# A change to a kernel

A Trainium2 kernel in Tile for eight cores. Each change is traced through the code before it is run; then its result is given, and at the end why.

## The inputs

From the reference program:

~~~python
kernel_name = 'mk_conv_preact_d2_conv_nchw384_34d6cf'
~~~

The reference program's inputs, by name, type and shape, before any split over the cores:

~~~text
x: bfloat16 [8, 384, 64, 64]
L0_conv_Wq: bfloat16 [384, 384]
L0_conv_bq: bfloat16 [384]
L0_conv_Wk: bfloat16 [384, 384]
L0_conv_bk: bfloat16 [384]
L0_conv_Wv: bfloat16 [384, 384]
L0_conv_bv: bfloat16 [384]
L0_conv_Wfc: bfloat16 [384, 384]
L0_conv_bfc: bfloat16 [384]
L1_conv_fft_filter: bfloat16 [384, 8, 5]
L1_conv_w_in: bfloat16 [384, 384]
L1_conv_w_dw: bfloat16 [384, 1, 3, 3]
L1_conv_w_out: bfloat16 [384, 192]
~~~

## The kernel

This version passes the check below.

~~~python
import numpy as np
import ml_dtypes
import concourse.bass as bass
import concourse.tile as tile
from concourse import mybir
from concourse.libnrt import (
    PhysicalAddress,
    get_dma_mask_from_physical,
    logical_to_physical_core_id,
)
DT = mybir.dt
BF = DT.bfloat16
F32 = DT.float32
AF = mybir.ActivationFunctionType
OP = mybir.AluOpType
ENG = mybir.EngineType
NP_BF = ml_dtypes.bfloat16
C = 384
NPR = 8
LANDINGS = ((0, 1, 2, 3, 4), (5, 6, 7))
PIECES = (slice(0, 2), slice(2, 3))
N_ENGINES = 8
def input_shard_spec():
    return {"x": (("core_a", "core_b", "hbm"), None, None, None)}
def _tables():
    inv = 1.0 / 10000.0 ** (np.arange(0, 192, 2, dtype=np.float64) / 192.0)
    freq = np.repeat(inv, 2)
    sign = np.concatenate([-np.ones(96), np.ones(96)])
    p = np.arange(128)
    cos = np.zeros((128, 12, 192))
    sin = np.zeros((128, 12, 192))
    for pr in range(8):
        a = (8 * pr + p // 16)[:, None] * freq[None]
        cos[:, pr], sin[:, pr] = np.cos(a), np.sin(a) * sign
    for pc in range(4):
        a = (16 * pc + p % 16)[:, None] * freq[None]
        cos[:, 8 + pc], sin[:, 8 + pc] = np.cos(a), np.sin(a) * sign
    return cos.astype(NP_BF), sin.astype(NP_BF)
def _dft():
    y, x = np.meshgrid(np.arange(8), np.arange(8), indexing="ij")
    phi = np.zeros((64, 64))
    sel = np.zeros((64, 40))
    k = 0
    for u in range(8):
        for v in range(8):
            u2, v2 = (-u) % 8, (-v) % 8
            if (u2, v2) < (u, v):
                continue
            arg = 2 * np.pi * (u * y + v * x) / 8
            waves = [np.cos(arg)] if (u2, v2) == (u, v) else [np.cos(arg), np.sin(arg)]
            for wv in waves:
                phi[k] = (wv / np.linalg.norm(wv)).ravel()
                if v <= 4 and v2 <= 4:
                    sel[k, u * 5 + v] += 0.5
                    sel[k, u2 * 5 + v2] += 0.5
                elif v <= 4:
                    sel[k, u * 5 + v] = 1.0
                else:
                    sel[k, u2 * 5 + v2] = 1.0
                k += 1
    assert k == 64
    phi2 = np.zeros((128, 128))
    for pt in range(2):
        pix = (y * 16 + pt * 8 + x).ravel()
        phi2[pt * 64 : pt * 64 + 64, pix] = phi
    sel2 = np.concatenate([sel, sel], 0)
    return phi2, sel2
def kernel(tc, ins, outs):
    nc = tc.nc
    out = outs[0]
    cos_np, sin_np = _tables()
    phi2, sel2 = _dft()
    grp = np.arange(C) // 12
    gm = (grp[:, None] == grp[None, :]).astype(NP_BF)
    const = lambda a, n: nc.inline_tensor(np.ascontiguousarray(a), name=n)
    d_cos = const(cos_np, "c_cos")
    d_sin = const(sin_np, "c_sin")
    d_mats = const(np.concatenate([phi2.T, phi2, np.eye(128), np.tile(np.eye(64), (2, 1)),
                                   np.kron(np.eye(2), np.ones((64, 64)))], 1).astype(NP_BF), "c_mats")
    d_sel = const(sel2.T.astype(NP_BF), "c_sel")
    d_gm = const(gm.reshape(3, 128, C).transpose(1, 0, 2), "c_gm")
    ov = out.rearrange("b (t p) (c h) w -> c p b t (h w)", p=128, c=8)
    from contextlib import ExitStack
    with ExitStack() as es:
        P = lambda name, bufs, **kw: es.enter_context(tc.tile_pool(name=name, bufs=bufs, **kw))
        PSUM = bass.MemoryType.PSUM
        pers = P("pers", 1)
        psum = P("psum", 5, space=PSUM)
        nc.scalar.preload_act_table_set("natural_log_exp_and_others")
        xr = [pers.tile([128, 3, 512], BF, name=f"x_{i}") for i in range(NPR)]
        mats = pers.tile([128, 4 * 128 + 64], BF, name="mats")
        FWD, INV, IDN = (mats[:, i * 128 : (i + 1) * 128] for i in range(3))
        ID64 = mats[:, 384:448]
        HB = mats[:, 448:576]
        gmt = pers.tile([128, 3, C], BF, name="gmt")
        wT = {n: pers.tile([128, 3, C], BF, name=f"wT_{n}") for n in ("in", "out")}
        warmw = pers.tile([128, 128], BF, name="warmw")
        warmx = pers.tile([128, 512], BF, name="warmx")
        H = pers.tile([128, C], F32, name="H")
        D = pers.tile([128, 27, 64], BF, name="D")
        t2 = [pers.tile([128, 66, 66], BF, name=f"t2_{t}") for t in range(3)]
        sm = lambda n, w, d=F32: pers.tile([128, w] if isinstance(w, int) else [128, *w], d, name=n)
        def bank(dtype=F32):
            return psum.tile([128, 512 if dtype == F32 else 1024], dtype, name="bank", tag="bank")
        def warm(n, rhs=None):
            ps = bank()
            for _ in range(n):
                nc.tensor.matmul(ps[:], warmw[:], (warmx if rhs is None else rhs)[:, 0:512], start=True, stop=True)
        def group_affine(st, tag, n, eps=1e-5):
            parts = sm(f"parts_{tag}", (3, 3, 2), BF)
            rest = sm(f"rest_{tag}", (3, 2))
            nc.vector.tensor_copy(parts[:, :, 0], st[:])
            nc.vector.tensor_tensor(out=rest[:], in0=st[:], in1=parts[:, :, 0], op=OP.subtract)
            nc.vector.tensor_copy(parts[:, :, 1], rest[:])
            nc.vector.tensor_tensor(out=parts[:, :, 2], in0=rest[:], in1=parts[:, :, 1], op=OP.subtract)
            g = psum.tile([128, 3, 6], F32, name="bank", tag="bank")
            for mt in range(3):
                kts = [kt for kt in range(3) if abs(kt - mt) < 2]
                for kt in kts:
                    nc.tensor.matmul(g[:, mt, :], gmt[:, kt, mt * 128 : mt * 128 + 128],
                                     parts[:, kt].rearrange("p s v -> p (s v)"), start=(kt == kts[0]), stop=(kt == kts[-1]))
            warm(5)
            gs = sm(f"gs_{tag}", (3, 2))
            nc.vector.tensor_reduce(out=gs[:], in_=g[:].rearrange("p m (s v) -> p m v s", v=2), op=OP.add,
                                    axis=mybir.AxisListType.X)
            nc.vector.tensor_scalar(out=gs[:], in0=gs[:], scalar1=1.0 / (12 * n), scalar2=None, op0=OP.mult)
            var, rs, nb = sm(f"var_{tag}", 3), sm(f"rs_{tag}", 3), sm(f"nb_{tag}", 3)
            nc.vector.tensor_tensor(out=var[:], in0=gs[:, :, 0], in1=gs[:, :, 0], op=OP.mult)
            nc.vector.tensor_tensor(out=var[:], in0=gs[:, :, 1], in1=var[:], op=OP.subtract)
            nc.vector.tensor_scalar(out=var[:], in0=var[:], scalar1=0.0, scalar2=eps, op0=OP.max, op1=OP.add)
            nc.scalar.activation(out=var[:], in_=var[:], func=AF.Ln)
            nc.scalar.activation(out=rs[:], in_=var[:], func=AF.Exp, scale=-0.5)
            nc.vector.scalar_tensor_tensor(out=nb[:], in0=gs[:, :, 0], scalar=-1.0, in1=rs[:], op0=OP.mult, op1=OP.mult)
            return rs, nb
        def to_pairs(ap):
            return ap.rearrange("p a (y x) -> p y a x", x=16)
        def rows(ap):
            return ap.rearrange("p (y a x) -> p y a x", a=4, x=16)
        es.enter_context(tc.manual_schedule(engines={ENG.PE, ENG.Activation, ENG.DVE, ENG.Pool, ENG.SP}))
        with tc.tile_pool(name="ph1", bufs=1) as ph1, tc.tile_pool(name="tmp1", bufs=2) as tmp, \
             tc.tile_pool(name="psG", bufs=1, space=PSUM) as psG:
            ld = nc.sync.dma_start
            ldT = nc.sync.dma_start_transpose
            wsrc = {"k": "L0_conv_Wk", "v": "L0_conv_Wv", "q": "L0_conv_Wq", "fc": "L0_conv_Wfc"}
            for n in wsrc:
                wT[n] = ph1.tile([128, 3, C], BF, name=f"wT_{n}")
            xv = ins["x"].rearrange("b (t p) (c h) w -> b c p t (h w)", p=128, c=8)
            row = lambda n: ins[n].rearrange("(a c) -> a c", a=1)
            cos = ph1.tile([128, 12, 192], BF, name="cos")
            sin = ph1.tile([128, 12, 192], BF, name="sin")
            bpad = ph1.tile([128, 3, C], BF, name="bpad")
            nc.gpsimd.memset(warmw[:], 0.0)
            nc.gpsimd.memset(warmx[:], 0.0)
            nc.gpsimd.memset(bpad[:], 0.0)
            wo = ph1.tile([128, 3, 192], BF, name="wo")
            fil = ph1.tile([128, 3, 40], BF, name="fil")
            wdw = ph1.tile([128, 3, 9], BF, name="wdw")
            sel = ph1.tile([40, 128], BF, name="sel")
            bfc_b = ph1.tile([128, 3], BF, name="bfc_b")
            for i in range(NPR):
                ld(out=xr[i][:], in_=xv[0, i])
            ld(out=gmt[:], in_=d_gm[:])
            ldT(out=wT["k"][:], in_=ins[wsrc["k"]][:, :])
            ld(out=bpad[0:1, 0], in_=row("L0_conv_bk"))
            ld(out=bpad[0:1, 1], in_=row("L0_conv_bv"))
            ld(out=cos[:], in_=d_cos[:])
            ld(out=sin[:], in_=d_sin[:])
            ld(out=bpad[0:1, 2], in_=row("L0_conv_bq"))
            ldT(out=wT["q"][:], in_=ins[wsrc["q"]][:, :])
            ld(out=mats[:], in_=d_mats[:])
            def late_loads():
                ld(out=bfc_b[:], in_=ins["L0_conv_bfc"].rearrange("(t p) -> p t", p=128))
                fil_v = ins["L1_conv_fft_filter"].rearrange("(q t c) u v -> q c t (u v)", q=2, t=3)
                wdw_v = ins["L1_conv_w_dw"].rearrange("(q t c) o u v -> q c t (o u v)", q=2, t=3)
                for q in range(2):
                    ld(out=fil[64 * q : 64 * q + 64], in_=fil_v[q])
                    ld(out=wdw[64 * q : 64 * q + 64], in_=wdw_v[q])
                ld(out=sel[:], in_=d_sel[:])
                ld(out=wo[:], in_=ins["L1_conv_w_out"].rearrange("(o p) c -> p o c", p=128))
                ldT(out=wT["v"][:], in_=ins[wsrc["v"]][:, :])
                ldT(out=wT["fc"][:], in_=ins[wsrc["fc"]][:, :])
                ldT(out=wT["in"][:], in_=ins["L1_conv_w_in"][:, :])
            ones = ph1.tile([128, 128], BF, name="ones")
            nc.gpsimd.memset(ones[:], 0.0)
            nc.gpsimd.memset(ones[0:1, :], 1.0)
            eps6 = ph1.tile([128, 1], F32, name="eps6")
            nc.gpsimd.memset(eps6[:], 1e-6)
            xnt = [ph1.tile([128, 12, 144], BF, name=f"xnt_{i}") for i in range(3)]
            for x_ in xnt:
                nc.gpsimd.memset(x_[:, :, 128:129], 1.0)
            GS = [ph1.tile([128, 4, 128], BF, name=f"GS_{j}") for j in range(3)]
            for g_ in GS:
                nc.gpsimd.memset(g_[:, 3, :], 0.0)
            kvT = ph1.tile([128, 3, 128], BF, name="kvT")
            nc.gpsimd.memset(kvT[:], 0.0)
            act_copy = lambda o, i: nc.scalar.copy(out=o, in_=i)
            bst = ph1.tile([128, 2, NPR, 6], F32, name="bst")
            as1 = ph1.tile([128, 2, NPR], F32, name="as1")
            for i in range(NPR):
                for t in range(2):
                    nc.vector.bn_stats(out=bst[:, t, i], in_=xr[i][:, t])
                junk = tmp.tile([128, 512], BF, name="junk")
                nc.scalar.activation(out=junk[:], in_=xr[i][:, 2], func=AF.Copy, accum_out=as1[:, 0, i : i + 1])
                junk = tmp.tile([128, 512], BF, name="junk")
                nc.scalar.activation(out=junk[:], in_=xr[i][:, 2], func=AF.Square, accum_out=as1[:, 1, i : i + 1])
                if i >= 3:
                    warm(2, xr[i][:, 0])
            st1 = sm("st1", (3, 2))
            mv = sm("mv", (2, 2))
            for t in range(2):
                nc.vector.bn_aggr(out=mv[:, t], in_=bst[:, t].rearrange("p a b -> p (a b)"))
            nc.vector.tensor_copy(st1[:, 0:2, 0], mv[:, :, 0])
            nc.vector.tensor_tensor(out=st1[:, 0:2, 1], in0=mv[:, :, 0], in1=mv[:, :, 0], op=OP.mult)
            nc.vector.tensor_tensor(out=st1[:, 0:2, 1], in0=st1[:, 0:2, 1], in1=mv[:, :, 1], op=OP.add)
            nc.vector.tensor_reduce(out=st1[:, 2, :], in_=as1[:], op=OP.add, axis=mybir.AxisListType.X)
            nc.vector.tensor_scalar(out=st1[:, 2, :], in0=st1[:, 2, :], scalar1=1.0 / 4096, scalar2=None, op0=OP.mult)
            rs1, nb1 = group_affine(st1, "1", 1)
            xn = [ph1.tile([128, 1536], BF, name=f"xn_{i}") for i in range(NPR)]
            xnv = [x_[:].rearrange("p (t a k) -> p t a k", t=3, a=4) for x_ in xn]
            phv = [x_[:].rearrange("p (a j k) -> p j a k", j=3, a=4) for x_ in xn]
            def normalise(i):
                for t in range(3):
                    nc.vector.tensor_scalar(out=to_pairs(xnv[i][:, t]), in0=rows(xr[i][:, t]),
                                            scalar1=rs1[:, t : t + 1], scalar2=nb1[:, t : t + 1],
                                            op0=OP.mult, op1=OP.add)
            normalise(0)
            G = psG.tile([128, 3, 512], F32, name="G", tag="G")
            jobs = [(n[0], int(n[1])) for n in "k0 k1 q0 k2 k3 q1 k4 k5 q2 k6 q3 k7 q4 q5 q6 q7".split()]
            st = [dict() for _ in jobs]
            def project(s):
                n, i = jobs[s]
                raw = st[s]["raw"] = tmp.tile([128, 4, C], BF, name="raw", bufs=4)
                for a in range(4):
                    ps = bank()
                    for ct in range(3):
                        nc.tensor.matmul(ps[:, 0:C], xnv[i][:, ct, a, :], wT[n][:, ct], start=(ct == 0), stop=False)
                    nc.tensor.matmul(ps[:, 0:C], ones[:], bpad[:, 0 if n == "k" else 2], start=False, stop=True)
                    nc.scalar.activation(out=raw[:, a], in_=ps[:, 0:C], func=AF.Copy, scale=0.125 if n == "q" else 1.0)
            def rope_mult(s):
                n, i = jobs[s]
                raw = st[s]["raw"]
                p1 = st[s]["p1"] = tmp.tile([128, 4, C], BF, name="p1", bufs=4)
                p2 = st[s]["p2"] = tmp.tile([128, 4, C], BF, name="p2", bufs=2)
                tabs = lambda tb: (tb[:, i].unsqueeze(1).to_broadcast([128, 4, 192]), tb[:, 8:12])
                sp = lambda ap: ap.rearrange("p a (s c) -> p a s c", s=2)
                for z in range(2):
                    zs = slice(192 * z, 192 * z + 192)
                    nc.vector.tensor_tensor(out=p1[:, :, zs], in0=raw[:, :, zs], in1=tabs(cos)[z], op=OP.mult)
                    nc.gpsimd.tensor_tensor(out=sp(p2[:, :, zs]), in0=sp(raw[:, :, zs])[:, :, ::-1, :],
                                            in1=sp(tabs(sin)[z]), op=OP.mult)
            def rope_add(s):
                p1, p2 = st[s]["p1"], st[s]["p2"]
                nc.vector.tensor_tensor(out=p1[:], in0=p1[:], in1=p2[:], op=OP.add)
            def exp(s):
                e = st[s]["e"] = tmp.tile([128, 4, C], BF, name="e", bufs=2)
                nc.scalar.activation(out=e[:], in_=st[s]["p1"][:], func=AF.Exp)
            def elu(s):
                n, i = jobs[s]
                p1, e = st[s]["p1"], st[s]["e"]
                ph = st[s]["ph"] = tmp.tile([128, 4, C], BF, name="ph", bufs=2)
                nc.vector.tensor_scalar(out=p1[:], in0=p1[:], scalar1=1.0, scalar2=None, op0=OP.add)
                nc.vector.tensor_scalar(out=e[:], in0=e[:], scalar1=1.0, scalar2=None, op0=OP.min)
                nc.vector.tensor_tensor(out=ph[:], in0=p1[:], in1=e[:], op=OP.max)
                if n == "q":
                    ldT(out=xn[i][:].rearrange("p (b k) -> p b k", k=128), in_=ph[:].rearrange("p a c -> p (a c)"))
            def consume(s):
                n, i = jobs[s]
                if n == "q":
                    return
                ph = st[s]["ph"]
                xt = xnt[i % 3][:].rearrange("p (t a) k -> p a t k", t=3)
                for a in range(4):
                    for j in range(3):
                        nc.tensor.matmul(G[:, j, 0:387], ph[:, a, 128 * j : 128 * j + 128], xt[:, a, :, 0:129],
                                         start=(i == 0 and a == 0), stop=(i == NPR - 1 and a == 3))
            def token_major(s):
                n, i = jobs[s]
                if n == "k":
                    ldT(out=xnt[i % 3][:, :, 0:128], in_=xn[i][:])
            bfc = sm("bfc", 3)
            wod = ph1.tile([128, 3, 3, 2, 64], BF, name="wod")
            def late_weights():
                nc.gpsimd.tensor_copy(bfc[:], bfc_b[:])
                for d in range(2):
                    nc.gpsimd.tensor_copy(wod[:, :, :, d, :], wo[:].rearrange("p o (t c) -> p o t c", t=3))
                for o in range(3):
                    ldT(out=wT["out"][:, :, o * 128 : o * 128 + 128], in_=wod[:, o].rearrange("p t d c -> p (t d c)"))
                nc.gpsimd.tensor_tensor(
                    out=D[:], in0=ID64.unsqueeze(1).to_broadcast([128, 27, 64]),
                    in1=wdw[:].rearrange("p t k -> p (t k)").unsqueeze(2).to_broadcast([128, 27, 64]), op=OP.mult)
                pt = bank(BF)
                for t in range(3):
                    nc.tensor.transpose(pt[0:40, t * 128 : t * 128 + 128], fil[:, t], IDN)
                filT = ph1.tile([40, C], BF, name="filT")
                act_copy(filT[:], pt[0:40, 0:C])
                ps = bank()
                nc.tensor.matmul(ps[:, 0:C], sel[:], filT[:], start=True, stop=True)
                act_copy(H[:], ps[:, 0:C])
            def borders():
                for t in range(3):
                    nc.gpsimd.memset(t2[t][:, 0, :], 0.0)
                    nc.gpsimd.memset(t2[t][:, 65, :], 0.0)
                    nc.gpsimd.memset(t2[t][:, 1:65, 0:1], 0.0)
                    nc.gpsimd.memset(t2[t][:, 1:65, 65:66], 0.0)
            ksum = sm("ksum", 3)
            KSB = ph1.tile([128, 3, 128], BF, name="KSB")
            GT = [ph1.tile([128, 4, 128], BF, name=f"GT_{j}") for j in range(3)]
            MT = [ph1.tile([128, C], BF, name=f"MT_{j}") for j in range(3)]
            def kv_evacuate():
                for j in range(3):
                    src = G[:, j, 0:387].rearrange("p (t k) -> p t k", t=3)[:, :, 0:128]
                    if j == 1:
                        act_copy(GS[j][:, 0:3], src)
                    else:
                        nc.vector.tensor_copy(GS[j][:, 0:3], src)
                    nc.vector.tensor_copy(GS[j][:, 3, 0:1], G[:, j, 128:129])
                nc.vector.tensor_copy(ksum[:], G[:, :, 128])
                for j in range(3):
                    nc.vector.tensor_scalar(out=KSB[:, j], in0=HB, scalar1=ksum[:, j : j + 1], scalar2=None, op0=OP.mult)
            def kv_transpose():
                for j in range(3):
                    pt = bank(BF)
                    for t in range(4):
                        nc.tensor.transpose(pt[:, 128 * t : 128 * t + 128], GS[j][:, t], IDN)
                    act_copy(GT[j][:], pt[:, 0:512].rearrange("p (t d) -> p t d", t=4))
            def kv_project():
                ps = bank()
                for j in range(3):
                    for t in range(4):
                        w = wT["v"][:, t] if t < 3 else bpad[:, 1]
                        nc.tensor.matmul(ps[:, 128 * j : 128 * j + 128], w[:, 128 * j : 128 * j + 128], GT[j][:, t],
                                         start=(t == 0), stop=(t == 3))
                for h in range(2):
                    hs = slice(64 * h, 64 * h + 64)
                    nc.vector.tensor_copy(kvT[hs, :, hs], ps[hs, 0:C].rearrange("p (j d) -> p j d", j=3)[:, :, hs])
            def kv_out():
                for j in range(3):
                    ps = bank()
                    nc.tensor.matmul(ps[:, 0:C], kvT[:, j], wT["fc"][:, j], start=True, stop=True)
                    act_copy(MT[j][:], ps[:, 0:C])
            s12 = sm("s12", (3, 2, NPR))
            s1, s2 = s12[:, :, 0], s12[:, :, 1]
            us = [None] * NPR
            rr = [None] * NPR
            def norm(i):
                z = psG.tile([128, 3, 512], F32, name="G", tag="G")
                for j in range(3):
                    nc.tensor.matmul(z[:, j], KSB[:, j], phv[i][:, j], start=True, stop=True)
                ln = tmp.tile([128, 3, 512], F32, name="ln", bufs=1)
                nc.scalar.activation(out=ln[:], in_=z[:], func=AF.Ln, bias=eps6[:])
                rr[i] = tmp.tile([128, 3, 512], BF, name="r", bufs=3)
                nc.scalar.activation(out=rr[i][:], in_=ln[:], func=AF.Exp, scale=-1.0)
            def scale(i):
                us[i] = tmp.tile([128, 3, 512], BF, name="u", bufs=3)
                eng = nc.vector if i < 2 else nc.gpsimd
                eng.tensor_tensor(out=us[i][:].rearrange("p j (a k) -> p j a k", a=4), in0=phv[i],
                                        in1=rr[i][:].rearrange("p j (a k) -> p j a k", a=4), op=OP.mult)
            def fc(i):
                for o in range(3):
                    ps = bank()
                    for j in range(3):
                        nc.tensor.matmul(ps[:], MT[j][:, o * 128 : o * 128 + 128],
                                         us[i][:, j].rearrange("p (a y x) -> p y a x", a=4, x=16),
                                         start=(j == 0), stop=(j == 2))
                    nc.vector.scalar_tensor_tensor(out=xr[i][:, o], in0=ps[:], scalar=bfc[:, o : o + 1], in1=xr[i][:, o],
                                                   op0=OP.add, op1=OP.add, accum_out=s1[:, o, i : i + 1])
            def square(i):
                for o in range(3):
                    junk = tmp.tile([128, 512], BF, name="junk")
                    if o < (2 if i == NPR - 1 else 1):
                        nc.scalar.activation(out=junk[:], in_=xr[i][:, o], func=AF.Square, accum_out=s2[:, o, i : i + 1])
                    else:
                        nc.vector.scalar_tensor_tensor(out=junk[:], in0=xr[i][:, o], scalar=1.0, in1=xr[i][:, o],
                                                       op0=OP.mult, op1=OP.mult, accum_out=s2[:, o, i : i + 1])
            ns = len(jobs)
            at = lambda f, s: f(s) if 0 <= s < ns else None
            at8 = lambda f, s: f(s) if 0 <= s < NPR else None
            KV = jobs.index(("k", NPR - 1)) + 4
            for s in range(KV + NPR + 3):
                t = s - KV - 1
                if s < ns and jobs[s][0] == "k" and jobs[s][1] + 1 < NPR:
                    normalise(jobs[s][1] + 1)
                at(token_major, s - 2)
                if t == 0:
                    kv_transpose()
                at8(norm, t)
                if t == 0:
                    kv_project()
                at(rope_add, s - 2)
                at(exp, s - 2)
                at(rope_mult, s - 1)
                at(consume, s - 4)
                if s == KV:
                    kv_evacuate()
                if t == 0:
                    kv_out()
                at(project, s)
                at8(scale, t)
                i = t - 1 if t < 3 else t - 2 if t > 3 else -1
                at8(fc, i)
                at8(square, i)
                at(elu, s - 3)
                if s == 0:
                    late_loads()
                if s == 5:
                    late_weights()
                if s == KV - 2:
                    borders()
            st2 = sm("st2", (3, 2))
            nc.vector.tensor_reduce(out=st2[:], in_=s12[:], op=OP.add, axis=mybir.AxisListType.X)
            rs2, nb2 = group_affine(st2, "2", 4096)
            nc.scalar.preload_act_table_set("gelu_and_others")
        with tc.tile_pool(name="ph2", bufs=1) as ph2, tc.tile_pool(name="tmp2", bufs=2) as tmp, \
             tc.tile_pool(name="psum2", bufs=3, space=PSUM) as psum2:
            turn = [0]
            def bank():
                turn[0] += 1
                pool = psum2 if turn[0] % 8 < 3 else psum
                return pool.tile([128, 512], F32, name="bank", tag="bank")
            xn2 = [None] * NPR
            tfs = [[None] * 4 for _ in range(NPR)]
            gs = [None] * NPR
            def normalise2(i):
                xn2[i] = tmp.tile([128, 3, 4, 128], BF, name="xn2")
                for t in range(3):
                    nc.vector.tensor_scalar(out=to_pairs(xn2[i][:, t]), in0=rows(xr[i][:, t]),
                                            scalar1=rs2[:, t : t + 1], scalar2=nb2[:, t : t + 1],
                                            op0=OP.mult, op1=OP.add)
            tts = [None] * NPR
            def project_in(i, a):
                ps = bank()
                for ct in range(3):
                    nc.tensor.matmul(ps[:, 0:C], xn2[i][:, ct, a, :], wT["in"][:, ct].rearrange("p (q t c) -> p t q c", q=2, t=3),
                                     start=(ct == 0), stop=(ct == 2))
                tt = tts[i][a] = tmp.tile([128, C], BF, name="tt", bufs=5)
                nc.scalar.copy(out=tt[:], in_=ps[:, 0:C])
            def fourier(i, a):
                ps = bank()
                nc.tensor.matmul(ps[:, 0:C], FWD, tts[i][a][:], start=True, stop=True)
                tf = tfs[i][a] = tmp.tile([128, C], BF, name="tf", bufs=8)
                nc.vector.tensor_tensor(out=tf[:], in0=ps[:, 0:C], in1=H[:], op=OP.mult)
            def forward(i):
                tts[i] = [None] * 4
                for a in range(3):
                    project_in(i, a)
                fourier(i, 0)
                project_in(i, 3)
                for a in range(1, 4):
                    fourier(i, a)
            def inverse(i):
                ps = [bank() for _ in range(3)]
                for a in range(4):
                    for t in range(3):
                        nc.tensor.matmul(ps[t][:, a * 128 : a * 128 + 128], tfs[i][a][:, t * 128 : t * 128 + 128], INV,
                                         start=True, stop=True)
                for t in range(3):
                    nc.scalar.copy(out=t2[t][:, 1 + 8 * i : 9 + 8 * i, 1:65].rearrange("p y (a x) -> p y a x", a=4),
                                   in_=ps[t][:].rearrange("p (a y x) -> p y a x", a=4, x=16))
            def depthwise(i):
                g1 = tmp.tile([128, 3, 256], BF, name="g1")
                g = gs[i] = tmp.tile([128, 3, 256], BF, name="g")
                for ts in ((0, 1), (2,)):
                    ps = [bank(), bank()]
                    for k, t in enumerate(ts):
                        for tap in range(9):
                            dy, dx = tap // 3, tap % 3
                            for q in range(2):
                                for j in range(2):
                                    y0 = 8 * i + 4 * j + dy
                                    nc.tensor.matmul(
                                        ps[q][64 * j : 64 * j + 64, 256 * k : 256 * k + 256],
                                        D[64 * q : 64 * q + 64, 9 * t + tap, :],
                                        t2[t][64 * q : 64 * q + 64, y0 : y0 + 4, dx : dx + 64],
                                        start=(tap == 0), stop=(tap == 8), tile_position=(64 * q, 64 * j))
                    n = len(ts)
                    pv = lambda q: ps[q][:, 0 : 256 * n].rearrange("p (t f) -> p t f", t=n)
                    sl = slice(ts[0], ts[0] + n)
                    nc.scalar.activation(out=g1[:, sl], in_=pv(0), func=AF.Gelu)
                    nc.vector.tensor_tensor(out=g[:, sl], in0=pv(1), in1=g1[:, sl], op=OP.mult)
            def project_out(i):
                for os in ((0, 1), (2,)):
                    ps = [bank(), bank()]
                    for k, o in enumerate(os):
                        for t in range(3):
                            for j in range(2):
                                nc.tensor.matmul(ps[j][:, 256 * k : 256 * k + 256],
                                                 wT["out"][64 * j : 64 * j + 64, t, o * 128 : o * 128 + 128],
                                                 gs[i][64 * j : 64 * j + 64, t], start=(t == 0), stop=(t == 2),
                                                 tile_position=(64 * j, 0))
                    n = len(os)
                    sl = slice(os[0], os[0] + n)
                    for j in range(2):
                        js = slice(256 * j, 256 * j + 256)
                        nc.vector.tensor_tensor(out=xr[i][:, sl, js],
                                                in0=ps[j][:, 0 : 256 * n].rearrange("p (t f) -> p t f", t=n),
                                                in1=xr[i][:, sl, js], op=OP.add)
            at8 = lambda f, s: f(s) if 0 <= s < NPR else None
            normalise2(0)
            for s in range(-1, NPR + 1):
                at8(inverse, s)
                at8(depthwise, s - 1)
                at8(normalise2, s + 2)
                at8(forward, s + 1)
                at8(project_out, s - 1)
            for chunks in LANDINGS:
                parts = [(c, sl) for c in chunks for sl in PIECES]
                land = [ph2.tile([128, 7, len(range(3)[sl]), 512], BF, name=f"land_{sl.start}", bufs=5) for c, sl in parts]
                every = [l[:, s] for l in land for s in range(7)]
                with tc.collective(replica_groups=[list(range(8))], shared_outs=every, sems=len(parts),
                                   stream=f"chunk{chunks[0]}") as cc:
                    for arm in tc.SwitchCoreId([ENG.Pool, ENG.SP], n=256):
                        rank = arm.logical % 8
                        if rank == 0:
                            cc.wait_entry_barrier(synchronizes=every)
                            for k, (c, sl) in enumerate(parts):
                                nc.sync.dma_start(out=ov[c][:, 0, sl], in_=xr[c][:, sl])
                                cc.wait_inc(cc.sems[k], 7 * N_ENGINES, acquire=[land[k][:, s] for s in range(7)])
                                for j, t in enumerate(range(3)[sl]):
                                    nc.sync.dma_start(out=ov[c][:, 1:8, t], in_=land[k][:, :, j])
                        else:
                            me = logical_to_physical_core_id(arm.logical, arm.node_id_4, trn_type="TRN2")
                            root = logical_to_physical_core_id(arm.logical - rank, arm.node_id_4, trn_type="TRN2")
                            mask = get_dma_mask_from_physical(me, root)
                            bits = [e for e in range(16) if mask >> e & 1][:N_ENGINES]
                            pa = PhysicalAddress.from_phys(root, node_id=arm.node_id_4)
                            for k, (c, sl) in enumerate(parts):
                                cc.remote_dma(land[k][:, rank - 1], xr[c][:, sl], remote_sem=cc.sems[k], pid=pa.pnc,
                                              routing_id=pa.rid, dma_engine_mask=sum(1 << e for e in bits))
~~~

## The check

Each version is built for the chip and then run in the instruction-level simulator with its race detector on. The run must end, and the outputs must be finite and agree with the reference within bounds. A version can fail by a data race, a semaphore race, a deadlock, NaN or inf, wrong values, a read of memory that it has not written, or a refusal by the build. The simulator fills memory that was never written with NaN and refuses most reads of bytes that still belong to an earlier tile. Tile gives a tile its slot at its first write; tiles of one tag take their slots in the order in which the code first writes them, while other ready work may be reordered; a deadlock over slots is found when the kernel is built.

## Change 1, to the kernel above

~~~diff
--- before.py
+++ after.py
@@ -18,7 +18,6 @@
 C = 384
 NPR = 8
 LANDINGS = ((0, 1, 2, 3, 4), (5, 6, 7))
-PIECES = (slice(0, 2), slice(2, 3))
 N_ENGINES = 8
 def input_shard_spec():
     return {"x": (("core_a", "core_b", "hbm"), None, None, None)}
@@ -79,7 +78,7 @@
                                    np.kron(np.eye(2), np.ones((64, 64)))], 1).astype(NP_BF), "c_mats")
     d_sel = const(sel2.T.astype(NP_BF), "c_sel")
     d_gm = const(gm.reshape(3, 128, C).transpose(1, 0, 2), "c_gm")
-    ov = out.rearrange("b (t p) (c h) w -> c p b t (h w)", p=128, c=8)
+    ov = out.rearrange("b (t p) h w -> p b t (h w)", p=128)
     from contextlib import ExitStack
     with ExitStack() as es:
         P = lambda name, bufs, **kw: es.enter_context(tc.tile_pool(name=name, bufs=bufs, **kw))
@@ -352,7 +351,7 @@
                 nc.scalar.activation(out=rr[i][:], in_=ln[:], func=AF.Exp, scale=-1.0)
             def scale(i):
                 us[i] = tmp.tile([128, 3, 512], BF, name="u", bufs=3)
-                eng = nc.vector if i < 2 else nc.gpsimd
+                eng = nc.gpsimd if 2 <= i < 6 else nc.vector
                 eng.tensor_tensor(out=us[i][:].rearrange("p j (a k) -> p j a k", a=4), in0=phv[i],
                                         in1=rr[i][:].rearrange("p j (a k) -> p j a k", a=4), op=OP.mult)
             def fc(i):
@@ -411,7 +410,7 @@
             rs2, nb2 = group_affine(st2, "2", 4096)
             nc.scalar.preload_act_table_set("gelu_and_others")
         with tc.tile_pool(name="ph2", bufs=1) as ph2, tc.tile_pool(name="tmp2", bufs=2) as tmp, \
-             tc.tile_pool(name="psum2", bufs=3, space=PSUM) as psum2:
+             tc.tile_pool(name="x2p", bufs=3) as x2p, tc.tile_pool(name="psum2", bufs=3, space=PSUM) as psum2:
             turn = [0]
             def bank():
                 turn[0] += 1
@@ -456,55 +455,82 @@
                 for t in range(3):
                     nc.scalar.copy(out=t2[t][:, 1 + 8 * i : 9 + 8 * i, 1:65].rearrange("p y (a x) -> p y a x", a=4),
                                    in_=ps[t][:].rearrange("p (a y x) -> p y a x", a=4, x=16))
+            def halves(i):
+                if i == 0:
+                    return (0, 3), 4, (0, 1)
+                if i == NPR - 1:
+                    return (54, 59), 5, (1, 0)
+                return (8 * i - 1, 8 * i + 3), 4, (0, 0)
+            first_row = lambda i: max(8 * i - 1, 0)
+            n_rows = lambda i: 7 if i == 0 else 9 if i == NPR - 1 else 8
+            groups = lambda i: ((0,), (1,), (2,)) if i == NPR - 1 else ((0, 1), (2,))
+            x2 = [None] * NPR
             def depthwise(i):
-                g1 = tmp.tile([128, 3, 256], BF, name="g1")
-                g = gs[i] = tmp.tile([128, 3, 256], BF, name="g")
-                for ts in ((0, 1), (2,)):
+                starts, n, _ = halves(i)
+                f = 64 * n
+                g1 = tmp.tile([128, 3, f], BF, name="g1", tag="g1", padded_shape=[128, 3, 320], bufs=1)
+                g = gs[i] = tmp.tile([128, 3, f], BF, name="g", tag="g", padded_shape=[128, 3, 320])
+                for ts in groups(i):
                     ps = [bank(), bank()]
                     for k, t in enumerate(ts):
                         for tap in range(9):
                             dy, dx = tap // 3, tap % 3
                             for q in range(2):
                                 for j in range(2):
-                                    y0 = 8 * i + 4 * j + dy
+                                    y0 = starts[j] + dy
                                     nc.tensor.matmul(
-                                        ps[q][64 * j : 64 * j + 64, 256 * k : 256 * k + 256],
+                                        ps[q][64 * j : 64 * j + 64, f * k : f * k + f],
                                         D[64 * q : 64 * q + 64, 9 * t + tap, :],
-                                        t2[t][64 * q : 64 * q + 64, y0 : y0 + 4, dx : dx + 64],
+                                        t2[t][64 * q : 64 * q + 64, y0 : y0 + n, dx : dx + 64],
                                         start=(tap == 0), stop=(tap == 8), tile_position=(64 * q, 64 * j))
-                    n = len(ts)
-                    pv = lambda q: ps[q][:, 0 : 256 * n].rearrange("p (t f) -> p t f", t=n)
-                    sl = slice(ts[0], ts[0] + n)
+                    m = len(ts)
+                    pv = lambda q: ps[q][:, 0 : f * m].rearrange("p (t f) -> p t f", t=m)
+                    sl = slice(ts[0], ts[0] + m)
                     nc.scalar.activation(out=g1[:, sl], in_=pv(0), func=AF.Gelu)
                     nc.vector.tensor_tensor(out=g[:, sl], in0=pv(1), in1=g1[:, sl], op=OP.mult)
             def project_out(i):
-                for os in ((0, 1), (2,)):
+                starts, n, skip = halves(i)
+                f = 64 * n
+                r0 = first_row(i)
+                x2[i] = x2p.tile([128, 3, 64 * n_rows(i)], BF, name="x2", tag="x2", padded_shape=[128, 3, 576], bufs=3)
+                for os in groups(i):
                     ps = [bank(), bank()]
                     for k, o in enumerate(os):
                         for t in range(3):
                             for j in range(2):
-                                nc.tensor.matmul(ps[j][:, 256 * k : 256 * k + 256],
+                                nc.tensor.matmul(ps[j][:, f * k : f * k + f],
                                                  wT["out"][64 * j : 64 * j + 64, t, o * 128 : o * 128 + 128],
                                                  gs[i][64 * j : 64 * j + 64, t], start=(t == 0), stop=(t == 2),
                                                  tile_position=(64 * j, 0))
-                    n = len(os)
-                    sl = slice(os[0], os[0] + n)
+                    m = len(os)
+                    sl = slice(os[0], os[0] + m)
                     for j in range(2):
-                        js = slice(256 * j, 256 * j + 256)
-                        nc.vector.tensor_tensor(out=xr[i][:, sl, js],
-                                                in0=ps[j][:, 0 : 256 * n].rearrange("p (t f) -> p t f", t=n),
-                                                in1=xr[i][:, sl, js], op=OP.add)
+                        lo, hi = starts[j] + skip[j], starts[j] + n
+                        cuts = [lo] + [r for r in range(lo + 1, hi) if r % 8 == 0] + [hi]
+                        for a, b in zip(cuts, cuts[1:]):
+                            px = ps[j][:, 0 : f * m].rearrange("p (t f) -> p t f", t=m)
+                            c = a // 8
+                            nc.vector.tensor_tensor(
+                                out=x2[i][:, sl, 64 * (a - r0) : 64 * (b - r0)],
+                                in0=px[:, :, 64 * (a - starts[j]) : 64 * (b - starts[j])],
+                                in1=xr[c][:, sl, 64 * (a - 8 * c) : 64 * (b - 8 * c)], op=OP.add)
             at8 = lambda f, s: f(s) if 0 <= s < NPR else None
             normalise2(0)
-            for s in range(-1, NPR + 1):
+            for s in range(-1, NPR):
                 at8(inverse, s)
-                at8(depthwise, s - 1)
+                at8(depthwise, s)
                 at8(normalise2, s + 2)
                 at8(forward, s + 1)
-                at8(project_out, s - 1)
+                at8(project_out, s)
             for chunks in LANDINGS:
-                parts = [(c, sl) for c in chunks for sl in PIECES]
-                land = [ph2.tile([128, 7, len(range(3)[sl]), 512], BF, name=f"land_{sl.start}", bufs=5) for c, sl in parts]
+                parts = [(c, t) for c in chunks for t in range(3)]
+                land = []
+                for c, t in parts:
+                    n = 64 * n_rows(c)
+                    if n_rows(c) == 8:
+                        land.append(ph2.tile([128, 7, n], BF, name=f"land_{t}", bufs=4))
+                    else:
+                        land.append(ph2.tile([128, 7, n], BF, name=f"edge_{t}", tag=f"edge_{t}", padded_shape=[128, 7, 576]))
                 every = [l[:, s] for l in land for s in range(7)]
                 with tc.collective(replica_groups=[list(range(8))], shared_outs=every, sems=len(parts),
                                    stream=f"chunk{chunks[0]}") as cc:
@@ -512,17 +538,17 @@
                         rank = arm.logical % 8
                         if rank == 0:
                             cc.wait_entry_barrier(synchronizes=every)
-                            for k, (c, sl) in enumerate(parts):
-                                nc.sync.dma_start(out=ov[c][:, 0, sl], in_=xr[c][:, sl])
+                            for k, (c, t) in enumerate(parts):
+                                px = slice(64 * first_row(c), 64 * (first_row(c) + n_rows(c)))
+                                nc.sync.dma_start(out=ov[:, 0, t, px], in_=x2[c][:, t])
                                 cc.wait_inc(cc.sems[k], 7 * N_ENGINES, acquire=[land[k][:, s] for s in range(7)])
-                                for j, t in enumerate(range(3)[sl]):
-                                    nc.sync.dma_start(out=ov[c][:, 1:8, t], in_=land[k][:, :, j])
+                                nc.sync.dma_start(out=ov[:, 1:8, t, px], in_=land[k][:])
                         else:
                             me = logical_to_physical_core_id(arm.logical, arm.node_id_4, trn_type="TRN2")
                             root = logical_to_physical_core_id(arm.logical - rank, arm.node_id_4, trn_type="TRN2")
                             mask = get_dma_mask_from_physical(me, root)
                             bits = [e for e in range(16) if mask >> e & 1][:N_ENGINES]
                             pa = PhysicalAddress.from_phys(root, node_id=arm.node_id_4)
-                            for k, (c, sl) in enumerate(parts):
-                                cc.remote_dma(land[k][:, rank - 1], xr[c][:, sl], remote_sem=cc.sems[k], pid=pa.pnc,
+                            for k, (c, t) in enumerate(parts):
+                                cc.remote_dma(land[k][:, rank - 1], x2[c][:, t], remote_sem=cc.sems[k], pid=pa.pnc,
                                               routing_id=pa.rid, dma_engine_mask=sum(1 << e for e in bits))
~~~

### Trace

1. Hunks in order.
 - `PIECES` is removed.
 - `ov` becomes `p b t (h w)`, with no chunk axis.
 - `scale` moves i = 6, 7 from Pool to DVE.
 - A new pool `x2p` (bufs=3) opens.
 - `halves`, `first_row`, `n_rows` and `groups` give row windows that lag the chunk by one row. `depthwise` uses tags `g1` (one buffer) and `g` (two), and free size `f`.
 - `project_out` writes a new tile `x2[i]`, tag `x2`, bufs=3, instead of updating `xr[i]` in place.
 - The main loop runs `depthwise(s)` and `project_out(s)`, ending at s = 7.
 - The landings have three parts per chunk, tags `land_0..2` (bufs=4) and `edge_0..2` (one buffer). Root stores and `cc.remote_dma` read `x2[c]`.

2. Name check. `PIECES` had uses in `parts`, in `land` and through `sl`; all are rewritten to `(c, t)`. `n_rows` and `first_row` are defined before the landing loop and stay in scope. No stale name remains.

3. `scale`. For i = 6 and 7, `us`, `phv` and `rr` are bf16 SBUF tiles, and a DVE `tensor_tensor` accepts them as it already does for i < 2. Tile orders `fc(i)` behind the write of `us[i]`. Legal.

4. Row windows. For i = 0, starts (0, 3), n = 4, skip (0, 1): rows 0–3 and 4–6, which is 7 rows = `n_rows(0)`. For i = 3, starts (23, 27): rows 23–30, 8 rows, `first_row` 23. For i = 7, starts (54, 59), n = 5, skip (1, 0): rows 55–58 and 59–63, 9 rows, `first_row` 55. Chunk 6 covers 47–54. All 64 rows are covered exactly once.

5. Does `depthwise(s)` read rows of `t2` that `inverse(s)` has not yet written? Padded row r+1 holds pixel row r, and `inverse(i)` writes padded rows 1+8i to 8+8i. For i = 3 the last read is y0 = 27+2, 4 rows: padded 29–32, and `inverse(3)` writes 25–32. For i = 0 the last is 3+2 to 8, and `inverse(0)` writes 1–8. For i = 7 the last is 59+2 to 65, the border row zeroed in `borders`. The first read for i = 7 is row 54, from chunk 6. Removing the one-step lag is sound.

6. PSUM widths. With n = 4, f = 256 and two groups fill 512 fp32 = 2048 bytes, one bank. With n = 5, f = 320, and `groups(7)` gives one t per bank: 1280 bytes. No matmul crosses a bank. Each `(q, j)` writes `ps[q]` at partition 64j with tile position (64q, 64j), so the two row tiles use separate banks in `depthwise`; `project_out` uses `ps[j]` for row tile 64j, separate as well.

7. Residual add. For i = 3, j = 0: lo = 23, hi = 27, cuts [23, 24, 27]; the first piece reads `xr[2]` at row 23-16 = 7, the second `xr[3]` rows 0–2. For i = 7, j = 0: lo = 55, hi = 59, cuts [55, 56, 59]; the first piece reads `xr[6]` row 7 and takes PSUM row 55-54 = 1. For i = 0, j = 1: lo = 4, hi = 7, PSUM offset 1. Each operand pair has equal length, with one PSUM input per DVE add. `xr` is no longer overwritten, so a neighbour chunk still holds its pre-convolution value.

8. SBUF space, since two pools grew. `pers`: `xr` 24576, `mats` 1152, `gmt` 2304, `wT` 4608, `warmw` 256, `warmx` 1024, `H` 1536, `D` 3456, `t2` 26136: 65048, plus about 800 of small padded tiles. `ph2`: land 3·4·7168 = 86016, edge 3·8064 = 24192. `tmp2`: `xn2` 6144, `tt` 3840, `tf` 6144, `g1` 1920, `g` 3840 = 21888. `x2p`: 3·3456 = 10368. Sum 208312 bytes. The Trainium skill states about 208 KiB usable per partition, 212992 bytes. It fits with 4680 bytes left.

9. Landing tiles. The first collective takes chunks 0–4: chunk 0 has 7 rows, one `edge_t`; chunks 1–4 take four `land_t`, matching bufs=4. The second takes 5 and 6 in `land_t` and 7 in `edge_t`, reusing slots after the first collective. No slot is demanded twice inside one collective. Shapes: `land[k][:]` [128, 7, n] meets `ov[:, 1:8, t, px]`, n = 64·`n_rows(c)` on both sides.

10. Slots of tag `x2`. `x2p.tile(..., tag="x2", ..., bufs=3)` is called eight times. `project_out(0)`, (1), (2) first write slots 0, 1, 2. `project_out(3)` needs a fourth slot, so one of `x2[0]` to `x2[2]` must be released. Who reads these tiles? Only `nc.sync.dma_start(out=ov[:, 0, t, px], in_=x2[c][:, t])` and `cc.remote_dma(land[k][:, rank - 1], x2[c][:, t], ...)`, both inside the first collective, written after the whole loop over s.

11. Can the first collective be moved ahead of `project_out(3)`? Its parts cover `(0, 1, 2, 3, 4)`, so its arms also read `x2[3]` and `x2[4]`. Those tiles have no slot until two of `x2[0]` to `x2[2]` are released, and each release follows all accessors, of which the readers lie in that same collective. Five tiles must be live at once for it; three slots exist. Treated as one scheduling unit, as a conditional block is, the switch gives a cycle: write of `x2[3]` → release of one of `x2[0]` to `x2[2]` → the collective → write of `x2[3]`.

12. Could per-part ordering break the cycle, with part (0, t) sent before part (3, t) is written? That would need DVE adds of `project_out(3)` to interleave with the inside of a `SwitchCoreId` block, which is scheduled as a whole. Written order offers no help either: the adds for chunks 3 to 7 all precede the collective. The earlier version had no such link, because the result went in place into the eight persistent `xr` tiles.

13. Weighing. Row arithmetic, banks, space and shapes all close. The `x2` tag has three slots, while the first collective needs five tiles live and is the only reader that could free them; this holds on every schedule and is met when slots are assigned. The forecast is a deadlock over slots, found by the build.

Verdict before the run: it deadlocks (chance of passing: 5 in 100).

### Result

The version deadlocked.

~~~text
concourse.bass_interp.DeadlockException: Deadlock detected!
Tile x2_2293 (needed by I-2308, InstTensorTensor from kernel.py::513) is waiting for a slot of tag 'x2' (without tag= or offset=, a tile's tag is its name) of pool 'x2p' (bufs=3); all of that tag's slots are held by x2_1668, x2_1875, x2_2084.
Tile bank_2343 (needed by I-2346, InstMatmult from kernel.py::481) is waiting for a slot of tag 'bank' (without tag= or offset=, a tile's tag is its name) of pool 'psum2' (bufs=3); all of that tag's slots are held by bank_2294, bank_2295, bank_2342.
If the tiles on a line above must be live at the same time, raise bufs= for their tag or give some of them another tag.
Core 0, ins I-2309, InstTensorTensor from kernel.py::513 deadlocked waiting for instruction I-2308, InstTensorTensor from kernel.py::513 to start in instruction I-2309
Core 0, ins I-2310, InstTensorTensor from kernel.py::513 deadlocked waiting for instruction I-2309, InstTensorTensor from kernel.py::513 to start in instruction I-2310
Core 0, ins I-2347, InstMatmult from kernel.py::481 deadlocked waiting for instruction I-2346, InstMatmult from kernel.py::481 to start in instruction I-2347
Core 0, ins I-2348, InstMatmult from kernel.py::481 deadlocked waiting for instruction I-2347, InstMatmult from kernel.py::481 to start in instruction I-2348
Core 0, ins I-2350, InstMatmult from kernel.py::481 deadlocked waiting for ins
~~~

## Trying a fix

Steps 10 and 11 found this: `x2_2293` is `x2[3]`, `I-2308` its first add, and the three holders are `x2[0]` to `x2[2]`. `bank_2343`, in `depthwise(4)`, is a consequence: `bank_2294` and `bank_2295` await those adds. Eight slots are required before the collectives.

~~~diff
--- before.py
+++ after.py
@@ -18,5 +18,5 @@
 C = 384
 NPR = 8
-LANDINGS = ((0, 1, 2, 3, 4), (5, 6, 7))
+LANDINGS = ((0, 1, 2, 3), (4, 5, 6, 7))
 N_ENGINES = 8
 def input_shard_spec():
@@ -493,5 +493,5 @@
                 f = 64 * n
                 r0 = first_row(i)
-                x2[i] = x2p.tile([128, 3, 64 * n_rows(i)], BF, name="x2", tag="x2", padded_shape=[128, 3, 576], bufs=3)
+                x2[i] = x2p.tile([128, 3, 64 * n_rows(i)], BF, name="x2", tag="x2", padded_shape=[128, 3, 576], bufs=8)
                 for os in groups(i):
                     ps = [bank(), bank()]
@@ -529,5 +529,5 @@
                     n = 64 * n_rows(c)
                     if n_rows(c) == 8:
-                        land.append(ph2.tile([128, 7, n], BF, name=f"land_{t}", bufs=4))
+                        land.append(ph2.tile([128, 7, n], BF, name=f"land_{t}", bufs=3))
                     else:
                         land.append(ph2.tile([128, 7, n], BF, name=f"edge_{t}", tag=f"edge_{t}", padded_shape=[128, 7, 576]))
~~~

Eight slots hold every `x2` tile until the collectives. They add 17280 bytes; `land_t` with three slots returns 21504, so step 8's total falls from 208312 to about 204100 of about 212,800. Each collective then has three full chunks and one edge chunk, 12 parts. The remaining risk is a hidden fault in the new row windows or in the reuse of landing slots by the second collective; both recount clean. Chance of passing: 85 in 100.

The patched version passed the check.

The pass confirms that eight `x2` slots with the new grouping and landing slots end the deadlock, and that no second fault lay behind it for the check; the patched version was not run on a chip. The patch cures the fault. No run separates its three edits. The sentence "Eight slots are required before the collectives" is therefore not shown: the cycle of step 11 asks for five slots with the first grouping and four with the new one, and no run tried a number between three and eight. It gives up the first collective's grouping: chunk 4 now waits for the second one, whose twelve landing tiles all reuse slots. The forecast's "about 204100" inherits step 8's omitted padding; the sum is 204160.

## Why change 1 failed

The deciding rule comes from the code and the message: a slot returns only after all of its tile's accessors, so tiles that are live together need as many slots, and no tile may wait for a release that lies behind its own write. Before the change the result went in place into the eight persistent `xr` tiles, which made no slot demand.

On a chip. The build stops while the instructions are being ordered, so no program exists and nothing reaches a chip.

The trace in hindsight. The forecast was right. Steps 10 and 11 decided it: three slots, a first collective needing five tiles, and the write of `x2[3]` as the one that stalls, as the message shows.

Step 8 is false in a count: "`t2` 26136" leaves out the 32-byte padding. Each `t2` tile is 8712 bytes, padded to 8736, so the three take 26208. The sum is 208312 + 72 = 208384 and "4680 bytes left" becomes about 4,400 of about 212,800; it still fits.

Steps 11 and 12 inferred that a `SwitchCoreId` block is scheduled whole, from the rule for conditional blocks; the deadlock agrees with it. The patched version keeps the same row windows, banks and residual adds, and so supports steps 4 to 7 in the simulator. It regroups the collectives and gives `land_t` three slots, so it does not test the arrangement of step 9 with chunks 0 to 4 and four slots.

To carry over. When a result moves from persistent buffers into a rotating tag, count against `bufs` the tiles that one later collective reads together, with any earlier tiles of the tag that are still unreleased, and check that no tile which the collective reads needs a slot that only that same collective can free.
